# A change to a kernel

A Trainium2 kernel in raw Bass. Each change is traced through the code before it is run; then its result is given, and at the end why.

## The inputs

The reference program's inputs, by name, type and shape:

~~~text
L0_attn_x: float32 [4, 512, 128]
L0_attn_norm_w: float32 [128]
L0_attn_Wq: float32 [128, 128]
L0_attn_Wk: float32 [128, 128]
L0_attn_Wv: float32 [128, 128]
L0_attn_Wbeta: float32 [8, 128]
L0_attn_bbeta: float32 [8]
L0_attn_Wig: float32 [8, 128]
L0_attn_big: float32 [8]
L0_attn_Wog: float32 [8, 128]
L0_attn_bog: float32 [8]
L0_attn_Wout: float32 [128, 128]
L0_attn_bout: float32 [128]
L0_ffn_weight: float32 [128, 128]
L0_ffn_aux_weight1: float32 [128, 128]
L0_ffn_aux_weight2: float32 [128, 128]
L0_ffn_bias: float32 [128]
L1_attn_weight: float32 [2048, 128]
L1_ffn_router_w: float32 [128, 8]
L1_ffn_router_b: float32 [8]
L1_ffn_w1: float32 [8, 128, 512]
L1_ffn_b1: float32 [8, 512]
L1_ffn_w2: float32 [8, 512, 128]
L1_ffn_b2: float32 [8, 128]
L1_ffn_game_emb: float32 [8, 128]
L2_attn_w_qkv: float32 [128, 384]
L2_attn_wo: float32 [128, 128]
L2_attn_lambda_q1: float32 [8]
L2_attn_lambda_q2: float32 [8]
L2_attn_lambda_k1: float32 [8]
L2_attn_lambda_k2: float32 [8]
L2_attn_norm_w: float32 [16, 8]
L2_ffn_router_w: float32 [8, 128]
L2_ffn_w1: float32 [8, 128, 512]
L2_ffn_w2: float32 [8, 512, 128]
L3_attn_Wq: float32 [128, 128]
L3_attn_Wk: float32 [128, 128]
L3_attn_Wv: float32 [128, 128]
L3_attn_norm_w: float32 [8, 16]
L3_attn_Wo: float32 [128, 128]
L3_attn_bo: float32 [128]
L3_attn_diff_weight: float32 []
L3_ffn_gate_w: float32 [128, 8]
L3_ffn_w1: float32 [8, 128, 64]
L3_ffn_w2: float32 [8, 64, 128]
L3_ffn_w3: float32 [8, 128, 64]
~~~

## The kernel

This version passes the check below. Parts that the changes do not touch are left out, as marked.

~~~python
from contextlib import ExitStack
import numpy as np
import concourse.bass as bass
from concourse import mybir
F32 = mybir.dt.float32
I32 = mybir.dt.int32
U32 = mybir.dt.uint32
BF16 = mybir.dt.bfloat16
ALU = mybir.AluOpType
ACT = mybir.ActivationFunctionType
AX = mybir.AxisListType.X
P = 128
B, L, C = 4, 512, 128
NT = B * L // P
TB = L // P
LN_EPS = 1e-5
E = 8
HI = 512
IT = HI // P
H3 = 64
NH0, DH0 = 8, 16
# ... lines 22 to 28 stand in the diff
        self.sem = ctx.enter_context(nc.semaphore(name))
        self.start = 0
    def at(self, n):
        return n + self.start
    def credit(self, eng):
        eng.sem_inc(self.sem, 1)
        self.start += 1
    def passed(self, n):
        self.start += n
# ... lines 38 to 40 left out
    def link(self, ins):
        self.n += 1
        ins.then_inc(self.counted.sem, 1)
        self.eng.wait_ge(self.counted.sem, self.counted.at(self.base + self.n))
def constants():
    r = np.arange(P)
    c = {"ident": np.eye(P, dtype=np.float32)}
    c["upto"] = (r[:, None] <= r[None, :]).astype(np.float32)
    c["after"] = (r[:, None] > r[None, :]).astype(np.float32)
    c["future"] = np.tile(np.where(r[:, None] > r[None, :], np.float32(NEG), np.float32(0)), (1, 4))
    c["headmask"] = (r[:, None] // DH0 == np.arange(NH0)[None, :]).astype(np.float32)
    c["blockmask"] = (r[:, None] // DH0 == r[None, :] // DH0).astype(np.float32)
    c["quarter"] = (r[:, None] // DH0 % 4 == np.arange(4)[None, :]).astype(np.float32)
    of_head = (np.arange(3 * NH0)[:, None] % NH0 == np.arange(NH0)[None, :]).astype(np.float32)
    c["headrows"] = np.repeat(of_head, P, axis=1)
    half = DH0 // 2
    inv = (1.0 / 10000.0 ** (np.arange(half, dtype=np.float32) / half)).astype(np.float32)
    ang = np.arange(L, dtype=np.float32)[:, None] * inv[None, :]
    cos = np.tile(np.cos(ang), (1, 2 * 2 * NH0)).astype(np.float32)
    sin = np.tile(np.concatenate([-np.sin(ang), np.sin(ang)], axis=1), (1, 2 * NH0)).astype(np.float32)
    c["cos"] = cos.reshape(TB, P, 256).transpose(1, 0, 2).reshape(P, -1)
    c["sin"] = sin.reshape(TB, P, 256).transpose(1, 0, 2).reshape(P, -1)
    c["prefer"] = np.tile((E - np.arange(E)).astype(np.float32), (P, 1))
# ... lines 64 to 72 stand in the diff
        sel = np.zeros((P, group, 4, dv + 1), np.float32)
        for q in range(group):
            for j in range(4):
                at = 32 * j + 16 * q
                sel[at:at + dv + 1, q, j] = np.eye(dv + 1, dtype=np.float32)
        c[f"sel{kind}"] = sel.reshape(P, group * 4 * (dv + 1))
    return c
# ... lines 80 to 96 left out
class Kernel:
    def __init__(self, nc, ctx, a, out):
# ... lines 99 to 102 left out
        sb = self.sb
        self.X = sb("X", [P, NT, C])
        self.N = sb("N", [P, NT, C])
# ... lines 106 to 111 left out
        self.psum = ctx.enter_context(nc.psum_tensor("psum", [P, 8, 512], F32))
        self.banks = [self.psum[:, i, :] for i in range(8)]
# ... lines 114 to 123 left out
        self.fixed = self.semaphore_of("da_fixed")
# ... lines 125 to 131 left out
        self.ahead = {n: self.semaphore_of(f"ahead_{n}") for n in "turned columns".split()}
        self.ahead["scored"] = self.semaphore_of("route_scored")
        names = "fresh stats moments variance root shift rows rows_act turned ready".split()
        self.norm = {n: self.semaphore_of(f"norm_{n}") for n in names}
    def sb(self, name, shape, dt=F32, ctx=None):
        return (ctx or self.ctx).enter_context(self.nc.sbuf_tensor(name, shape, dt))
# ... lines 138 to 140 left out
    def dram(self, name, shape):
        if name not in self.drams:
            self.drams[name] = self.nc.dram_tensor(name, shape, F32).ap()
        return self.drams[name]
# ... lines 145 to 197 left out
    def store_batch(self, sp, b):
        t = slice(b * TB, (b + 1) * TB)
        sp.dma_start(self.out[:, t, :], self.X[:, t, :]).then_inc(self.semaphore_of("stored").sem, 16)
    def store(self):
        stored = self.semaphore_of("stored")
        with self.nc.Block() as block:
            @block.sync
            def _(sp):
                sp.dma_start(self.out, self.X[:]).then_inc(stored.sem, 16)
                sp.wait_ge(stored.sem, 16)
    def moments(self, dve, b):
        S = self.norm
# ... lines 210 to 215 left out
        S = self.norm
# ... lines 217 to 221 left out
        S = self.norm
# ... lines 223 to 228 left out
    def parts_of(self, kind):
        if kind not in self.parts:
            self.parts[kind] = self.nc.dram_tensor(f"parts{kind}", (2, B, 8, P, L), BF16).ap()
# ... lines 232 to 235 left out
    def store_fixed(self, sp, kind, FIX):
        sp.wait_ge(self.fixed_set.sem, self.fixed_set.at(1))
        for b in range(B):
            for s in range(2):
                sp.dma_start(self.parts_of(kind)[s, b, 6:].rearrange("c p t -> p c t"),
                             FIX[:, s].unsqueeze(1).broadcast_to([P, 2, L])).then_inc(self.fixed.sem, 16)
# ... lines 242 to 247 left out
        S, banks = self.ahead, self.banks
# ... lines 249 to 268 left out
        S = self.ahead
# ... lines 270 to 276 left out
        S, rs = self.norm, self.rs
# ... lines 278 to 282 left out
    def norm_all_rows(self, act):
        S, rs = self.norm, self.rs
        self.norm_root(act)
        act.wait_ge(S["shift"].sem, S["shift"].at(1))
        for b in range(B):
# ... lines 288 to 290 left out
            last.then_inc(S["rows"].sem, 1)
    def norm_rows_passed(self):
        S = self.norm
# ... lines 294 to 296 left out
    def norm_rows(self, dve):
        S, rs = self.norm, self.rs
# ... lines 299 to 301 left out
        for b in range(B):
# ... lines 303 to 305 left out
            ins.then_inc(S["rows"].sem, 1)
# ... lines 307 to 312 left out
        S, rs = self.norm, self.rs
# ... lines 314 to 318 left out
        S = self.norm
# ... lines 320 to 328 left out
        S = self.norm
# ... lines 330 to 333 left out
    def norm_rows_done(self, eng, b):
        S = self.norm
        eng.wait_ge(S["rows"].sem, S["rows"].at(b + 1))
# ... lines 337 to 341 left out
        S = self.norm
# ... lines 343 to 368 left out
        w, banks, X = self.f0w, self.banks, self.X
# ... lines 370 to 449 left out
    def gla(self):
        nc, a, X, nT, banks, psum = self.nc, self.a, self.X, self.nT, self.banks, self.psum
        stage = ExitStack()
        def sb(name, shape, dt=F32):
            return self.sb(f"g_{name}", shape, dt, stage)
# ... lines 455 to 478 left out
        HS = sb("HS", [P, 2, P])
# ... lines 480 to 492 left out
        M = sb("M", [P, B, C])
# ... lines 494 to 500 left out
        S = {n: self.semaphore_of(f"gla_{n}") for n in names + loop_names}
        with nc.Block() as block:
            @block.sync
            def _(sp):
                if not fetched:
                    self.load_gla(sp)
                sp.wait_ge(S["split"].sem, 1)
# ... lines 508 to 541 left out
            def _(act):
# ... lines 543 to 547 left out
                act.activation(Z[:, 3], Z[:, 3], ACT.Ln, bias=1.0).then_inc(S["exps"].sem, 1)
# ... lines 549 to 556 left out
            def _(dve):
# ... lines 558 to 581 left out
                dve.tensor_tensor(CP[:, 2], CR[:, 0], CP[:, 1], ALU.subtract).then_inc(S["split"].sem, 1)
# ... lines 583 to 612 left out
        with nc.Block() as block:
# ... lines 614 to 620 left out
            def _(pool):
                def stage_tile(it):
                    need(pool, "proj", it, -1)
                    pool.tensor_copy(HS[:, it.p, :], nT[:, bass.ds(it.column, P)]).then_inc(S["tile"].sem, 1)
# ... lines 625 to 643 left out
            def _(pe):
# ... lines 645 to 674 left out
                def mixed(it):
# ... lines 676 to 678 left out
                    for g in range(4):
                        pe.matmul(banks[7][32 * g:32 * g + 32, 0:P], M[:, it.b, 32 * g:32 * g + 32], QE[:, it.p],
# ... lines 681 to 687 left out
                    last.then_inc(S["mixed"].sem, 1)
# ... lines 689 to 696 left out
                def step(c, b, first, last):
# ... lines 698 to 706 left out
                    mixed(now)
# ... lines 708 to 718 left out
            def _(act):
                act.preload_act_table(ACT.Exp)
                def decay(it):
                    need(act, "expo", it, 1)
                    need(act, "attn", it, -3)
                    for h in range(NH0):
                        last = act.activation(D[:, it.b, h * P:(h + 1) * P], banks[1 + h // 4][:, h % 4 * P:(h % 4 + 1) * P],
                                              ACT.Exp, bias=NCUM[:, bass.ds(it.tile, 1), h].rearrange("p o -> p o"))
# ... lines 727 to 731 left out
                def take_y(it):
                    need(act, "mixed", it, 1)
# ... lines 734 to 749 left out
            def _(dve):
                def early(it):
# ... lines 752 to 755 left out
                    angles = bass.ds(it.angles, 2 * C)
# ... lines 757 to 778 left out
                def state(it):
                    need(dve, "masked", it, 1)
                    dve.scalar_tensor_tensor(out=M[:, it.b, :], in0=M[:, it.b, :], scalar=MD[:, bass.ds(it.tile, 1)],
                                             in1=UM[:], op0=ALU.mult, op1=ALU.add).then_inc(S["state"].sem, 1)
                def residual(it):
                    need(dve, "outp", it, 1)
                    xt = X[:, bass.ds(it.tile, 1)].rearrange("p o c -> p (o c)")
# ... lines 786 to 816 left out
    def moe(self, kind):
        nc, a, X, N, nT, rt, banks = self.nc, self.a, self.X, self.N, self.nT, self.rt, self.banks
        one, K = kind == 1, kind
        M = K * NT
        R = SLOT_TILES[kind]
        AHEAD, DEEP = 12, 5
        TURNS, UPS = 5, 2 if one else 3
        XS, HS, YS = 6, UPS + 1, 12
        IN_FLIGHT, OUT_FLIGHT = 6, 4
        stage = ExitStack()
        def sb(name, shape, dt=F32):
            return self.scratch(f"m_{name}", shape, dt, stage)
        fixed = sb("fixed", [P, FIXED[kind]])
# ... lines 830 to 833 left out
        OH = sb("OH", [P, E, M], BF16)
        RESET = sb("RESET", [P, E, M], BF16)
        UPCOUNT = sb("UPCOUNT", [P, E, M], BF16)
# ... lines 837 to 842 left out
        UNTIL = sb("UNTIL", [P, E])
        BASE = sb("BASE", [P, E])
        POS = sb("POS", [P, E, M])
        PSUM = sb("PSUM", [P, M])
        PI = sb("PI", [P, 3, M], I32)
        PF = sb("PF", [P, 2, M])
        EQ = sb("EQ", [P, M, R], BF16)
# ... lines 850 to 856 stand in the diff
        EIDI = sb("EIDI", [P, R], I32)
        W = sb("W", [P, DEEP, HI])
        DOWN = sb("DOWN", [P, E, HI])
        XG = sb("XG", [P, AHEAD, P])
        XT = sb("XT", [P, XS, P])
        H = sb("H", [P, HS, IT * P])
        Y = sb("Y", [P, YS, P])
# ... lines 864 to 866 left out
        YB = [N[:]] + ([] if one else [sb("YB", [P, NT, C])[:]])
        aux = [(fixed[:], f"fixed{kind}"), (UPTO[:], "upto")]
        if one:
            b1 = sb("b1", [P, E, IT])
            b2 = sb("b2", [P, NT * P])
            game = sb("game", [P, E])
            TB1 = sb("TB1", [P, R, IT, E])
            B1 = sb("B1", [P, R, IT])
            TG = sb("TG", [P, R, E])
            GAME = sb("GAME", [P, 2, R])
# ... lines 877 to 890 stand in the diff
        resident = self.semaphore_of("moe_resident")
        gathered = [self.semaphore_of(f"moe_gathered{i}") for i in range(IN_FLIGHT)]
        scattered = [self.semaphore_of(f"moe_scattered{i}") for i in range(OUT_FLIGHT)]
        weights = [self.semaphore_of(f"moe_weights{i}") for i in range(DEEP)]
        back = [self.semaphore_of(f"moe_back{b}") for b in range(B)]
# ... lines 896 to 902 stand in the diff
        counts = {}
        up_banks = [banks[i] for i in (2, 3, 4, 7)[:UPS + 1]]
        def turn_at(r):
            return banks[r % 2][:, 0:P]
        def down_at(r):
            return banks[5 + r % 2][:, 0:P]
        with nc.Block() as block:
            @block.sync
            def _(sp):
# ... lines 912 to 921 stand in the diff
                    self.store_fixed(sp, 2, FIX)
                sp.wait_ge(S["experts"].sem, S["experts"].at(1))
                for r in range(R):
                    e = sp.value_load(EIDI[0:1, r:r + 1], min_val=0, max_val=E - 1)
                    if r >= DEEP:
                        sp.wait_ge(S["up"].sem, S["up"].at(r - DEEP + 1))
                    sp.dma_start(W[:, r % DEEP, :], w[bass.ds(e, 1), :, 0:HI].rearrange("e p n -> p (e n)")
                                 ).then_inc(weights[r % DEEP].sem, 16)
                for i in range(OUT_FLIGHT):
# ... lines 931 to 937 stand in the diff
            @block.gpsimd
            def _(pool):
# ... lines 940 to 945 stand in the diff
                    if r >= AHEAD:
                        pool.wait_ge(S["turned"].sem, S["turned"].at(r - AHEAD + 1))
# ... lines 948 to 964 stand in the diff
                for r in range(R):
                    scatter(r)
                    if r + AHEAD < R:
                        gather(r + AHEAD)
            @block.tensor
            def _(pe):
                def turn(r):
                    pe.wait_ge(gathered[r % IN_FLIGHT].sem, gathered[r % IN_FLIGHT].at(16 * (r // IN_FLIGHT + 1)))
                    if r >= 2:
                        pe.wait_ge(S["xt"].sem, S["xt"].at(r - 1))
                    pe.transpose(turn_at(r), XG[:, r % AHEAD, :], self.ident[:]).then_inc(S["turned"].sem, 1)
# ... lines 976 to 986 left out
                def down(r, e):
# ... lines 988 to 992 left out
                    for it in range(IT):
                        last = pe.matmul(down_at(r), H[:, r % HS, it * P:(it + 1) * P], DOWN[:, bass.ds(e, 1), it * P:(it + 1) * P].rearrange("p e n -> p (e n)"),
                                         start=(it == 0), stop=(it == IT - 1))
                    last.then_inc(S["down"].sem, 1)
                def bias(b):
                    if b == 0:
                        pe.wait_ge(S["chosen_t"].sem, S["chosen_t"].at(2))
                    if b:
                        pe.wait_ge(S["added"].sem, S["added"].at(b))
                    pe.matmul(banks[7], OHT[:], b2[:, b * L:(b + 1) * L], start=True, stop=True
                              ).then_inc(S["bias"].sem, 1)
# ... lines 1004 to 1007 left out
                pe.wait_ge(S["constants"].sem, S["constants"].at(2))
                pe.wait_ge(S["chosen"].sem, S["chosen"].at(1))
                pe.matmul(banks[1][:, M * E:(M + 1) * E], ONESB[:], UPCOUNT[:, :, M - 1], start=True, stop=True)
                pe.matmul(banks[1][:, 0:M * E], ONESB[:], UPCOUNT[:].rearrange("p e m -> p (e m)"), start=True, stop=False)
                pe.matmul(banks[1][:, 0:M * E], UPTOB[:], OH[:].rearrange("p e m -> p (e m)"), start=False, stop=True
                          ).then_inc(S["ranked"].sem, 1)
                if one:
                    pe.matmul(banks[7][:, 0:P], OH[:].rearrange("p e m -> p (e m)"), self.identb[:],
                              start=True, stop=True).then_inc(S["chosen_t"].sem, 1)
                pe.wait_ge(S["placed"].sem, S["placed"].at(1))
                for m in range(M):
                    pe.wait_ge(S["spread"].sem, S["spread"].at(m + 1))
                    last = pe.matmul(banks[2][:, 0:2 * R], OHS[:, m, :], RHS[:, m].rearrange("p a r -> p (a r)"),
                                     start=(m == 0), stop=(m == M - 1))
                last.then_inc(S["inverted"].sem, 1)
                pe.wait_ge(S["experts"].sem, S["experts"].at(1))
# ... lines 1024 to 1033 left out
                for r in range(R):
                    if r + TURNS < R:
                        turn(r + TURNS)
                    if r + UPS < R:
                        up(r + UPS)
                    down(r, of)
                    if r + 1 < R:
                        of = expert(r + 1)
                    if one and r in (2, 4, 6, 8):
                        bias((2, 4, 6, 8).index(r))
                if self.routes:
                    unread(3, 12)
                    for i in range(OUT_FLIGHT):
                        pe.wait_ge(scattered[i].sem, scattered[i].at(16 * len(range(i, R, OUT_FLIGHT))))
# ... lines 1048 to 1052 left out
            def _(act):
# ... lines 1054 to 1060 left out
                else:
                    act.wait_ge(S["chosen_t"].sem, S["chosen_t"].at(1))
                    act.activation(OHT[:], banks[7][:, 0:P], ACT.Copy).then_inc(S["chosen_t"].sem, 1)
                act.preload_act_table(ACT.Gelu)
                for r in range(R):
                    act.wait_ge(S["up"].sem, S["up"].at(r + 1))
                    if r >= HS:
                        act.wait_ge(S["down"].sem, S["down"].at(r - HS + 1))
                    if one:
                        if r == 0:
                            act.wait_ge(S["tabled"].sem, S["tabled"].at(1))
                        for it in range(IT):
                            s = slice(it * P, (it + 1) * P)
                            last = act.activation(H[:, r % HS, s], up_banks[r % len(up_banks)][:, s], ACT.Gelu, bias=B1[:, r, it:it + 1])
# ... lines 1075 to 1078 left out
                if not one:
                    for b in range(B):
                        act.wait_ge(back[b].sem, back[b].at(32))
                        if b == 0:
                            act.wait_ge(S["weighed"].sem, S["weighed"].at(1))
                        for t in range(b * TB, (b + 1) * TB):
                            last = act.activation(YB[1][:, t, :], YB[1][:, t, :], ACT.Copy, scale=CW[:, 1, t:t + 1])
                        last.then_inc(S["mixed"].sem, 1)
# ... lines 1087 to 1093 left out
            def _(dve):
# ... lines 1095 to 1097 left out
                def over(col):
                    return col.unsqueeze(2).broadcast_to(s3)
                def best_of(values, value, into):
                    ch.link(dve.tensor_reduce(value, values, AX, ALU.max))
                    ch.link(dve.tensor_tensor(tie, values, over(value), ALU.is_equal))
                    ch.link(dve.tensor_tensor(tie, tie, self.prefer[:].unsqueeze(1).broadcast_to(s3), ALU.mult))
                    ch.link(dve.tensor_reduce(best[:, :, 0], tie, AX, ALU.max))
                    return dve.tensor_tensor(into, tie, over(best[:, :, 0]), ALU.is_equal)
# ... lines 1106 to 1109 left out
                ch.link(dve.tensor_tensor(logits, banks[2][:, 0:NT * E].rearrange("p (t e) -> p t e", e=E),
                                          over(self.rs[:, 2, :]), ALU.mult))
# ... lines 1112 to 1114 left out
                else:
# ... lines 1116 to 1118 left out
                    ch.link(best_of(v, CS[:, 1], oh[:, NT:M, :]))
                dve.wait_ge(S["constants"].sem, S["constants"].at(1))
                dve.tensor_tensor_scan(UPCOUNT[:].rearrange("p e m -> p (e m)"), RESET[:].rearrange("p e m -> p (e m)"),
                                       OH[:].rearrange("p e m -> p (e m)"), 0.0, ALU.mult, ALU.add
                                       ).then_inc(S["chosen"].sem, 1)
                if not one:
                    dve.tensor_tensor(best[:, :, 0], CS[:, 1], CS[:, 0], ALU.subtract)
                    dve.tensor_tensor(v, logits, over(CS[:, 0]), ALU.subtract).then_inc(S["shifted"].sem, 1)
                dve.wait_ge(small.sem, small.at(16 * len(aux)))
                dve.tensor_copy(COLS[:], const["cols"])
                dve.wait_ge(S["ranked"].sem, S["ranked"].at(1))
                dve.wait_ge(S["chosen"].sem, S["chosen"].at(1))
                count = banks[1][:, M * E:(M + 1) * E]
                rank = banks[1][:, 0:M * E].rearrange("p (e m) -> p e m", e=E)
                tri = const["tri"].rearrange("p (a b) -> p a b", a=E)
                ch.link(dve.tensor_tensor(GT[:], count.unsqueeze(2).broadcast_to([P, E, 16]),
                                          const["over"].unsqueeze(1).broadcast_to([P, E, 16]), ALU.is_gt))
                ch.link(dve.tensor_reduce(TILES[:], GT[:], AX, ALU.add))
                ch.link(dve.tensor_tensor(TRI[:], TILES[:].unsqueeze(1).broadcast_to([P, E, E]), tri, ALU.mult))
                ch.link(dve.tensor_reduce(FROM[:], TRI[:], AX, ALU.add))
                dve.tensor_tensor(UNTIL[:], FROM[:], TILES[:], ALU.add)
                ch.link(dve.tensor_scalar(BASE[:], FROM[:], float(P), -1.0, ALU.mult, ALU.add))
                ch.link(dve.tensor_tensor(POS[:], rank, BASE[:].unsqueeze(2).broadcast_to([P, E, M]), ALU.add))
# ... lines 1142 to 1146 left out
                ch.link(dve.tensor_copy(PF[:], PI[:, 1:3]))
                ch.link(dve.tensor_tensor(EQ[:], PF[:, 0].unsqueeze(2).broadcast_to([P, M, R]),
                                          const["slots"].unsqueeze(1).broadcast_to([P, M, R]), ALU.is_equal))
                dve.tensor_tensor(RHS[:, :, 0, :], EQ[:], const["tile"].unsqueeze(2).broadcast_to([P, M, R]), ALU.mult)
                dve.tensor_scalar(RHS[:, :, 1, :], EQ[:], const["row"], None, ALU.mult).then_inc(S["placed"].sem, 1)
                for m in range(M):
# ... lines 1153 to 1166 stand in the diff
                dve.tensor_scalar(EIDI[:], EID[:], float(E - 1), None, ALU.min).then_inc(S["experts"].sem, 1)
                if not one:
                    z, second, total = best[:, :, 2], best[:, :, 1], best[:, :, 3]
                    dve.wait_ge(S["powered"].sem, S["powered"].at(1))
                    ch.link(dve.tensor_reduce(z, e, AX, ALU.add))
                    ch.link(dve.reciprocal(CS[:, 0], z))
# ... lines 1173 to 1176 left out
                    dve.tensor_tensor(CW[:], CS[:], best[:, :, 5].unsqueeze(1).broadcast_to([P, 2, NT]), ALU.mult
                                      ).then_inc(S["weighed"].sem, 1)
                if one:
                    is_of = AFTER[:, 1]
                    ch.link(dve.tensor_tensor(is_of, FROM[:].unsqueeze(1).broadcast_to(sr),
                                              const["slots"].unsqueeze(2).broadcast_to(sr), ALU.is_le))
                    ch.link(dve.tensor_tensor(is_of, AFTER[:, 1], AFTER[:, 0], ALU.subtract))
                    dve.tensor_tensor(TG[:], is_of, game[:].unsqueeze(1).broadcast_to(sr), ALU.mult)
                    ch.link(dve.tensor_tensor(TB1[:], is_of.unsqueeze(2).broadcast_to([P, R, IT, E]),
                                              b1[:].rearrange("p e n -> p n e").unsqueeze(1).broadcast_to([P, R, IT, E]),
# ... lines 1187 to 1200 left out
                def y(r):
                    dve.wait_ge(S["down"].sem, S["down"].at(r + 1))
                    if r >= YS:
                        before = r - YS
                        dve.wait_ge(scattered[before % OUT_FLIGHT].sem,
                                    scattered[before % OUT_FLIGHT].at(16 * (before // OUT_FLIGHT + 1)))
                    dve.tensor_scalar(Y[:, r % YS, :], down_at(r), 0.5 if one else 1.0, None, ALU.mult
                                      ).then_inc(S["y"].sem, 1)
                def add_bias(b):
                    t = slice(b * TB, (b + 1) * TB)
                    dve.wait_ge(S["bias"].sem, S["bias"].at(b + 1))
                    dve.scalar_tensor_tensor(out=X[:, t, :], in0=banks[7].rearrange("p (t c) -> p t c", t=TB),
                                             scalar=0.5, in1=X[:, t, :], op0=ALU.mult, op1=ALU.add
                                             ).then_inc(S["added"].sem, 1)
                for r in range(TURNS):
                    xt(r)
                for r in range(R):
                    if r + TURNS < R:
# ... lines 1219 to 1222 left out
                if one:
                    dve.wait_ge(S["added"].sem, S["added"].at(B))
                for b in range(B):
# ... lines 1226 to 1231 left out
                    if not one:
                        ch.link(ins)
                        dve.wait_ge(S["mixed"].sem, S["mixed"].at(b + 1))
                        ins = dve.tensor_tensor(X[:, t, :], YB[1][:, t, :], X[:, t, :], ALU.add)
                    ins.then_inc(fresh.sem, 1)
                    if b:
                        dve.wait_ge(fresh.sem, fresh.at(b))
                        self.moments(dve, b - 1)
                dve.wait_ge(fresh.sem, fresh.at(B))
                self.moments(dve, B - 1)
                self.spread_of(dve)
# ... lines 1243 to 1255 stand in the diff
        self.ahead_passed()
        fresh.passed(B)
        if fix_now:
            self.fixed_set.passed(1)
        resident.passed(16 * E)
        for i in range(IN_FLIGHT):
            gathered[i].passed(16 * len(range(i, R, IN_FLIGHT)))
        for i in range(OUT_FLIGHT):
            scattered[i].passed(16 * len(range(i, R, OUT_FLIGHT)))
        for i in range(DEEP):
            weights[i].passed(16 * len(range(i, R, DEEP)))
        for b in range(B):
            back[b].passed(16 * K)
        if one:
            S["tabled"].passed(1)
            S["chosen_t"].passed(2)
            S["bias"].passed(B)
            S["added"].passed(B)
        else:
            S["shifted"].passed(1)
            S["powered"].passed(1)
            S["mixed"].passed(B)
            S["weighed"].passed(1)
        stage.close()
    def ffn3(self):
        nc, X, nT, cw, rt, rs, banks = self.nc, self.X, self.nT, self.cw, self.rt, self.rs, self.banks
# ... lines 1282 to 1297 left out
        S = {n: self.semaphore_of(f"f3_{n}") for n in "cols ct parts expand z tanh h".split()}
        S |= {n: self.semaphore_of(f"moe_{n}") for n in ("spread", "constants")}
        S |= {"proj": self.semaphore_of("moe_up"), "out": self.semaphore_of("moe_down"), "x": self.semaphore_of("gla_x")}
        S |= {n: self.semaphore_of(f"route_{n}") for n in ("step", "shifted", "powered")}
        stored = self.semaphore_of("stored")
# ... lines 1303 to 1305 left out
        with nc.Block() as block:
            @block.sync
            def _(sp):
# ... lines 1309 to 1312 left out
                if self.last:
# ... lines 1314 to 1316 left out
                    sp.wait_ge(stored.sem, stored.at(16 * B))
            @block.gpsimd
            def _(pool):
                pool.wait_ge(weights.sem, 48)
                pool.tensor_copy(SELB[:], self.f3sel[:]).then_inc(S["constants"].sem, 1)
# ... lines 1322 to 1324 left out
            def _(pe):
# ... lines 1326 to 1333 left out
                def columns(b):
# ... lines 1335 to 1338 left out
                    last.then_inc(S["cols"].sem, 1)
# ... lines 1340 to 1349 left out
                def down(b, t):
# ... lines 1351 to 1370 left out
                pe.wait_ge(S["constants"].sem, S["constants"].at(1))
# ... lines 1372 to 1375 left out
                for u in range(U):
# ... lines 1377 to 1379 left out
                    if u >= IT:
                        down(u // IT - 1, u % IT)
                for t in range(TB):
                    down(B - 1, t)
            @block.scalar
            def _(act):
# ... lines 1386 to 1394 left out
                def take(b):
                    act.wait_ge(S["cols"].sem, S["cols"].at(b + 1))
# ... lines 1397 to 1418 left out
            def _(dve):
                ch = Chain(dve, S["step"])
                s3 = [P, NT, E]
                v, e, best, tie, logits, second, chosen, rest = (rt[:, k] for k in range(8))
                def over(col):
# ... lines 1424 to 1430 left out
                def routed():
# ... lines 1432 to 1440 left out
                    dve.tensor_tensor(v, logits, over(best[:, :, 0]), ALU.subtract).then_inc(S["shifted"].sem, 1)
# ... lines 1442 to 1518 left out
    def diff_attention(self, kind):
        nc, a, X, N, nT, psum, banks = self.nc, self.a, self.X, self.N, self.nT, self.psum, self.banks
        width, dims = {2: (32, 4), 3: (64, 8)}[kind]
        slots = P // width
        stacks = 4 // slots
        per_b = 8 // stacks
        items = B * per_b
        rows = 6 * dims
# ... lines 1527 to 1534 left out
        def sb(name, shape, dt=F32):
            return self.sb(f"{name}_{kind}", shape, dt, stage)
# ... lines 1537 to 1576 left out
        S = {n: self.semaphore_of(f"at_{n}") for n in names}
# ... lines 1578 to 1582 left out
        fixed = self.fixed
# ... lines 1584 to 1623 left out
        def where(n, j):
            b, g = divmod(n, per_b)
            slot = j % slots
            rows = slice(slot // half_slots * 64, slot // half_slots * 64 + 64)
# ... lines 1628 to 1633 left out
        with nc.Block() as block:
            @block.sync
            def _(sp):
                done = ("qk_high", "qk_mid", "qk_low")
                load(sp)
                for b in range(B):
# ... lines 1640 to 1646 left out
                    if b == 0:
                        sp.wait_ge(fixed.sem, fixed.at(32 * B))
# ... lines 1649 to 1666 left out
            def _(pe):
# ... lines 1668 to 1700 left out
                def place(n, s):
# ... lines 1702 to 1709 left out
                    last.then_inc(S["placed"].sem, 1)
# ... lines 1711 to 1730 left out
                def gather(u):
# ... lines 1732 to 1737 left out
                    last.then_inc(S["gathered"].sem, 1)
# ... lines 1739 to 1784 left out
            def _(act):
# ... lines 1786 to 1800 left out
                def shift(n, s):
                    act.wait_ge(S["placed"].sem, S["placed"].at(stacks * n + s + 1))
# ... lines 1803 to 1806 left out
                def take(u):
                    act.wait_ge(S["value"].sem, S["value"].at(GROUP * (u + 1)))
                    if u:
                        act.wait_ge(S["gathered"].sem, S["gathered"].at(u))
# ... lines 1811 to 1832 left out
                act.wait_ge(fixed.sem, fixed.at(32 * B))
# ... lines 1834 to 1861 left out
            def _(dve):
                mixed = Chain(dve, S["mixed"])
# ... lines 1864 to 1877 left out
                def keep(u):
                    b, g = divmod(u, per_bg)
                    dve.wait_ge(S["gathered"].sem, S["gathered"].at(u + 1))
# ... lines 1881 to 1914 left out
                if kind == 2:
# ... lines 1916 to 1923 left out
                    dve.tensor_scalar(NW[:], NW[:], 0.2, None, ALU.mult).then_inc(S["weighed"].sem, 1)
                else:
# ... lines 1926 to 1929 left out
                    dve.tensor_scalar(BO[:], BO[:], MIX[:, 1:2], None, ALU.mult).then_inc(S["weighed"].sem, 1)
# ... lines 1931 to 1953 left out
            def _(pool):
# ... lines 1955 to 1958 left out
                def negate(n):
                    pool.wait_ge(S["reduced"].sem, at8("reduced", n, 7))
                    if n:
                        pool.wait_ge(S["placed"].sem, S["placed"].at(stacks * n))
                    nm = NM[:].rearrange("p t (j w) -> p t j w", w=width)
                    pool.tensor_copy(nm[:, :, :, rows], MAXI[:, n % 2]).then_inc(S["high_neg"].sem, 1)
# ... lines 1965 to 1982 left out
                def bias(b):
                    s = slice(b * TB, (b + 1) * TB)
                    pool.wait_ge(S["weighed"].sem, S["weighed"].at(1))
# ... lines 1986 to 2007 left out
                if kind == 2:
                    pool.wait_ge(S["weighed"].sem, S["weighed"].at(1))
# ... lines 2010 to 2044 left out
    def attention1(self):
        nc, a, X, N, nT, psum, banks = self.nc, self.a, self.X, self.N, self.nT, self.psum, self.banks
        slots, width, rows = 2, 64, 48
        per_b = NH1 // slots
        items = B * per_b
        copies = (((0, (0, 1, 2)), (1, (3, 5)), (2, (4,))), ((0, (2, 3, 4)), (1, (1, 5)), (2, (0,))))
        stage = ExitStack()
        def sb(name, shape, dt=F32):
            return self.sb(f"{name}_1", shape, dt, stage)
# ... lines 2054 to 2065 left out
        S = {n: self.semaphore_of(f"at_{n}") for n in names}
# ... lines 2067 to 2091 left out
        with nc.Block() as block:
# ... lines 2093 to 2120 left out
            def _(pe):
# ... lines 2122 to 2151 left out
                def gather(n, j):
# ... lines 2153 to 2160 left out
                    last.then_inc(S["gathered"].sem, 1)
# ... lines 2162 to 2189 left out
            def _(act):
# ... lines 2191 to 2199 left out
                def exp(n, i):
                    kt, j = divmod(i, slots)
                    if i == 0 and n >= 2:
                        act.wait_ge(S["value"].sem, at2("value", n - 2, 1))
                        act.wait_ge(S["inverted"].sem, S["inverted"].at(n - 1))
# ... lines 2205 to 2237 left out
            def _(dve):
# ... lines 2239 to 2243 left out
                def invert(n):
# ... lines 2245 to 2247 left out
                    dve.reciprocal(INV[:, n % 2], SUMS[:, n % 2]).then_inc(S["inverted"].sem, 1)
                def take(n, j):
                    dve.wait_ge(S["value"].sem, at2("value", n, j))
                    if n:
                        dve.wait_ge(S["gathered"].sem, at2("gathered", n - 1, j))
                    dve.tensor_copy(OT[:, j, :], banks[4 + j]).then_inc(S["taken"].sem, 1)
                def join(n, j):
                    dve.wait_ge(S["gathered"].sem, at2("gathered", n, j))
                    dve.wait_ge(S["inverted"].sem, S["inverted"].at(n + 1))
# ... lines 2257 to 2312 left out
    def attention_out(self, kind, ON, WO, MIX, EX, RM, G):
        nc, X, banks = self.nc, self.X, self.banks
        fresh = self.norm["fresh"]
        step, sqrt_in, sqrt_out, ready, proj, turned, taken = (
            self.semaphore_of(f"out_{n}") for n in "step sqrt_in sqrt_out ready proj turned taken".split())
# ... lines 2318 to 2397 left out
def everywhere(v):
    return np.ascontiguousarray(np.broadcast_to(np.asarray(v).reshape(1, -1), (P, np.asarray(v).size)))
def layout(i):
# ... lines 2401 to 2414 left out
    for n in (1, 2):
        down = i[f"L{n}_ffn_w2"].reshape(E, IT, P, C).transpose(0, 2, 1, 3).reshape(E, P, IT * C)
# ... lines 2417 to 2449 left out
~~~

## The check

Each version is built for the chip and then run in the instruction-level simulator with its race detector on. The run must end, and the outputs must be finite and agree with the reference within bounds. A version can fail by a data race, a semaphore race, a deadlock, NaN or inf, wrong values, a read of memory that it has not written, or a refusal by the build. The simulator fills memory that was never written with NaN and refuses most reads of bytes that still belong to an earlier tile.

## Change 1, to the kernel above

~~~diff
--- before.py
+++ after.py
@@ -22,7 +22,7 @@
 NH1 = 16
 SM_SCALE = 8 ** -0.5
 SLOT_TILES = {1: NT + E - 1, 2: 2 * NT + E - 1}
-FIXED = {k: 16 + E * E + P + k * NT + 1 + 2 * n for k, n in SLOT_TILES.items()}
+FIXED = {k: 16 + E * E + P + k * NT + 1 + n for k, n in SLOT_TILES.items()}
 NEG = -1e30
 class Signal:
     def __init__(self, nc, ctx, name):
@@ -64,9 +64,8 @@
     for k, n in SLOT_TILES.items():
         m = k * NT
         cols = [128.0 * np.arange(16), (np.arange(E)[None, :] < np.arange(E)[:, None]).reshape(-1), np.arange(P),
-                1.0 + np.arange(m)]
-        per_row = [r[:, None], (m + 1 + np.arange(n))[None, :] * P + r[:, None]]
-        c[f"fixed{k}"] = np.concatenate([everywhere(np.concatenate(cols))] + per_row + [everywhere(np.arange(n))],
+                np.arange(m) - float(P)]
+        c[f"fixed{k}"] = np.concatenate([everywhere(np.concatenate(cols)), r[:, None], everywhere(np.arange(n))],
                                         axis=1).astype(np.float32)
     c["f3sel"] = np.repeat(np.tile(np.eye(E, dtype=np.float32), (3, 1)), H3, axis=1)
     for kind, dv, group in ((2, 8, 2), (3, 16, 1)):
@@ -850,7 +849,7 @@
         RHS = sb("RHS", [P, M, 2, R], BF16)
         OHS = sb("OHS", [P, M, P], BF16)
         LOW = sb("LOW", [P, R])
-        SLOT = sb("SLOT", [P, 3, R])
+        SLOT = sb("SLOT", [P, 2, R])
         ROWS = sb("ROWS", [P, 2, R], I32)
         AFTER = sb("AFTER", [P, 2, R, E])
         EID = sb("EID", [P, R])
@@ -877,14 +876,14 @@
             OHT = sb("OHT", [P, P])
             aux += [(b1[:], "b1"), (b2[:], "b2"), (game[:], "game")]
         small = self.semaphore_of("stage_load")
-        rows_dram = self.dram("rows", ((1 + NT) * P, C))
-        y_dram = self.dram(f"y{kind}", ((1 + M + R) * P, C))
+        rows_dram = self.dram("rows", (NT * P, C))
+        y_dram = self.dram(f"y{kind}", (M * P, C))
         def load(sp):
             for dst, name in aux:
                 sp.dma_start(dst, a[name]).then_inc(small.sem, 16)
         fresh = self.norm["fresh"]
         names = ("chosen ranked placed spread inverted indexed experts tabled turned xt up gelu "
-                 "down y chosen_t bias added mixed weighed constants").split()
+                 "down y chosen_t bias added mixed weighed constants cleared").split()
         S = {n: self.semaphore_of(f"moe_{n}") for n in names}
         S |= {n: self.semaphore_of(f"route_{n}") for n in ("step", "shifted", "powered")}
         stored = self.semaphore_of("moe_stored")
@@ -896,7 +895,7 @@
         w = a[f"w_{kind}"]
         at = 0
         const = {}
-        for name, n in (("over", 16), ("tri", E * E), ("cols", P), ("tile", M), ("row", 1), ("spare", R), ("slots", R)):
+        for name, n in (("over", 16), ("tri", E * E), ("cols", P), ("tile", M), ("row", 1), ("slots", R)):
             const[name] = fixed[:, at:at + n]
             at += n
         s3, sr = [P, NT, E], [P, R, E]
@@ -912,10 +911,8 @@
                 load(sp)
                 for b in range(B):
                     sp.wait_ge(self.norm["rows"].sem, self.norm["rows"].at(b + 1))
-                    sp.dma_start(rows_dram[(1 + b * TB) * P:(1 + (b + 1) * TB) * P].rearrange("(t p) c -> p t c", p=P),
+                    sp.dma_start(rows_dram[b * TB * P:(b + 1) * TB * P].rearrange("(t p) c -> p t c", p=P),
                                  N[:, b * TB:(b + 1) * TB, :]).then_inc(stored.sem, 16)
-                    if b == 0:
-                        sp.dma_start(rows_dram[0:P], N[:, 0, :]).then_inc(stored.sem, 16)
                 for e in range(E):
                     sp.dma_start(DOWN[:, e, :], w[e, :, HI:2 * HI]).then_inc(resident.sem, 16)
                 if fix_now:
@@ -931,7 +928,7 @@
                     sp.wait_ge(scattered[i].sem, scattered[i].at(16 * len(range(i, R, OUT_FLIGHT))))
                 for b in range(B):
                     for k in range(K):
-                        m = 1 + k * NT + b * TB
+                        m = k * NT + b * TB
                         sp.dma_start(YB[k][:, b * TB:(b + 1) * TB, :],
                                      y_dram[m * P:(m + TB) * P].rearrange("(t p) c -> p t c", p=P)
                                      ).then_inc(back[b].sem, 16)
@@ -940,6 +937,7 @@
                 pool.memset(ONESB[:], 1.0)
                 pool.memset(RESET[:, :, 1:M], 1.0)
                 pool.memset(RESET[:, :, 0:1], 0.0).then_inc(S["constants"].sem, 1)
+                pool.memset(XG[:], 0.0).then_inc(S["cleared"].sem, 1)
                 pool.wait_ge(small.sem, small.at(16 * len(aux)))
                 pool.tensor_scalar(UPTOB[:], UPTO[:], 1.0, None, ALU.subtract).then_inc(S["constants"].sem, 1)
                 def gather(r):
@@ -948,17 +946,18 @@
                     if r >= IN_FLIGHT:
                         pool.wait_ge(gathered[r % IN_FLIGHT].sem, gathered[r % IN_FLIGHT].at(16 * (r // IN_FLIGHT)))
                     pool.indirect_dma_start(XG[:, r % AHEAD, :], None, rows_dram,
-                                            bass.IndirectOffsetOnAxis(ap=ROWS[:, 0, r:r + 1].bitcast(U32), axis=0)
-                                            ).then_inc(gathered[r % IN_FLIGHT].sem, 16)
+                                            bass.IndirectOffsetOnAxis(ap=ROWS[:, 0, r:r + 1].bitcast(U32), axis=0),
+                                            bounds_check=NT * P - 1, oob_is_err=False).then_inc(gathered[r % IN_FLIGHT].sem, 16)
                 def scatter(r):
                     pool.wait_ge(S["y"].sem, S["y"].at(r + 1))
                     if r >= OUT_FLIGHT:
                         pool.wait_ge(scattered[r % OUT_FLIGHT].sem, scattered[r % OUT_FLIGHT].at(16 * (r // OUT_FLIGHT)))
                     pool.indirect_dma_start(y_dram, bass.IndirectOffsetOnAxis(ap=ROWS[:, 1, r:r + 1].bitcast(U32), axis=0),
-                                            Y[:, r % YS, :], None).then_inc(scattered[r % OUT_FLIGHT].sem, 16)
+                                            Y[:, r % YS, :], None, bounds_check=M * P - 1, oob_is_err=False).then_inc(scattered[r % OUT_FLIGHT].sem, 16)
                 if fix_now:
                     self.fill_fixed(pool, FIX)
-                pool.wait_ge(stored.sem, stored.at(16 * (B + 1)))
+                pool.wait_ge(stored.sem, stored.at(16 * B))
+                pool.wait_ge(S["cleared"].sem, S["cleared"].at(1))
                 pool.wait_ge(S["indexed"].sem, S["indexed"].at(1))
                 for r in range(AHEAD):
                     gather(r)
@@ -1153,14 +1152,13 @@
                     dve.tensor_scalar(OHS[:, m, :], COLS[:], PF[:, 1, m:m + 1], None, ALU.is_equal
                                       ).then_inc(S["spread"].sem, 1)
                 dve.wait_ge(S["inverted"].sem, S["inverted"].at(1))
-                d, spare, back_by = SLOT[:, 0], SLOT[:, 1], SLOT[:, 2]
-                ch.link(dve.tensor_copy(LOW[:], banks[2][:, R:2 * R]))
+                d, back_by = SLOT[:, 0], SLOT[:, 1]
+                ch.link(dve.tensor_scalar(LOW[:], banks[2][:, R:2 * R], float(P * P), None, ALU.add))
                 ch.link(dve.scalar_tensor_tensor(out=d, in0=banks[2][:, 0:R], scalar=float(P), in1=LOW[:], op0=ALU.mult,
                                                  op1=ALU.add))
-                dve.scalar_tensor_tensor(out=spare, in0=d, scalar=float(P), in1=const["spare"], op0=ALU.is_lt, op1=ALU.mult)
-                ch.link(dve.tensor_scalar(back_by, d, float((1 + NT) * P), -float(NT * P), ALU.is_ge, ALU.mult))
-                dve.tensor_tensor(ROWS[:, 0], d, back_by, ALU.add)
-                dve.tensor_tensor(ROWS[:, 1], d, spare, ALU.add).then_inc(S["indexed"].sem, 1)
+                dve.tensor_copy(ROWS[:, 1], d)
+                ch.link(dve.tensor_scalar(back_by, d, float(NT * P), -float(NT * P), ALU.is_ge, ALU.mult))
+                dve.tensor_tensor(ROWS[:, 0], d, back_by, ALU.add).then_inc(S["indexed"].sem, 1)
                 ch.link(dve.tensor_tensor(AFTER[:, 0], UNTIL[:].unsqueeze(1).broadcast_to(sr),
                                           const["slots"].unsqueeze(2).broadcast_to(sr), ALU.is_le))
                 ch.link(dve.tensor_reduce(EID[:], AFTER[:, 0], AX, ALU.add))
@@ -1243,13 +1241,13 @@
                 counts["step"] = ch.n
         self.ahead["scored"].passed(B)
         S["constants"].passed(2)
-        for n in ("chosen", "ranked", "placed", "inverted", "indexed", "experts"):
+        for n in ("chosen", "ranked", "placed", "inverted", "indexed", "experts", "cleared"):
             S[n].passed(1)
         S["step"].passed(counts["step"])
         S["spread"].passed(M)
         for n in ("turned", "xt", "up", "gelu", "down", "y"):
             S[n].passed(R)
-        stored.passed(16 * (B + 1))
+        stored.passed(16 * B)
         small.passed(16 * len(aux))
         self.norm_rows_passed()
         self.moments_passed()
~~~

### Trace

1. Hunks in order.
 - `FIXED`: one run of `n` columns fewer.
 - `constants()`: "tile" becomes `np.arange(m) - float(P)`, and the "spare" columns go.
 - `SLOT`: `[P, 3, R]` to `[P, 2, R]`.
 - DRAM: `rows` becomes `(NT*P, C)`, `y{kind}` becomes `(M*P, C)`. A semaphore `moe_cleared` is added.
 - The `const` walk loses "spare".
 - sp: row stores start at block 0, the extra store of block 0 goes, and read-back uses `m = k * NT + b * TB`.
 - pool: new memset of XG with a `cleared` increment, `bounds_check`/`oob_is_err=False` on both indirect DMAs, waits `stored.at(16 * B)` and `cleared.at(1)`.
 - dve: new arithmetic for LOW, d and ROWS.
 - Bookkeeping: `cleared` passed by 1, `stored` passed by `16 * B`.

2. Constants layout. The host array is 16 + 64 + 128 + M columns, then one row column, then n slot columns. The walk takes over 16, tri 64, cols 128, tile M, row 1, slots R. For kind 1 both give 16+64+128+16+1+23 = 248, and `FIXED[1]` is the same sum. For kind 2: 16+64+128+32+1+39 = 280 on both sides. The order matches, and no printed line still names `const["spare"]`.

3. Does the negative tile number survive BF16? RHS is BF16 and takes `EQ * tile`. The values are -128..-113 for kind 1 and -128..-97 for kind 2, integers of magnitude at most 128, exact with 8 significant bits. The row values 0..127 are exact too. No valid m makes tile zero.

4. The inversion by hand. OHS is one-hot over position in the slot and EQ over the slot, so an occupied (position, slot) receives one token.
 - Token m=0, row 5: banks[2] holds -128 in column r and 5 in column R+r. LOW = 5 + 16384 = 16389; d = -128*128 + 16389 = 5.
 - Middle, m=15, row 127: d = -113*128 + 16511 = 2047.
 - Kind 2, m=31, row 127: d = -97*128 + 16511 = 4095.
 - Empty position: both sums are 0 and d = 16384.
 All are exact in fp32. The scatter index is d: occupied positions cover 0..M*P-1, empty ones exceed M*P-1 (2047 or 4095).

5. Gather index. `back_by` is -2048 where `d >= NT*P`. Kind 2, d=2048 gives 0 and 4095 gives 2047, the same token's row. Kind 1 never meets the threshold for an occupied place. Empty gives 16384 - 2048 = 14336, above `NT * P - 1 = 2047`. The result is never negative, so the U32 bitcast keeps it above the bound. Both empty indices are therefore dropped with `oob_is_err=False`.

6. DVE ordering. `tensor_copy(ROWS[:, 1], d)` follows the link on d, so d is complete. The Trainium skill warns that the drain does not protect a same-engine read-after-write; `back_by` is linked before `ROWS[:, 0]` reads it, and d is linked before all three of its readers. ROWS[:, 1] carries no increment itself. Could pool see it unfinished? The strict-FIFO VectorE next runs the `back_by` instruction, and its link waits for that completion before `ROWS[:, 0]` starts and later raises `indexed`. The copy is ahead of both, with a whole completed instruction in between. LOW is now a `tensor_scalar` with a single PSUM input and an fp32 SBUF output, legal on VectorE.

7. Are skipped XG rows defined? Writer: `pool.memset(XG[:], 0.0).then_inc(S["cleared"].sem, 1)` covers all 12 slots. First trips: gathers 0..11 are issued after `pool.wait_ge(S["cleared"].sem, S["cleared"].at(1))`, so the memset cannot land on top of gathered data. PE waits on `gathered`, which follows that wait, so its read of a zeroed row is ordered. Middle trip r=12, slot 0: a skipped row keeps gather 0's data or zero, both finite; reuse waits `turned.at(1)`, after PE read slot 0. Last gather, r=22 (kind 1), slot 10, waits `turned.at(11)`. The stale values feed only empty positions: the transpose puts each position in a column, the matmuls carry columns independently, and the scatter drops them.

8. Does the completion count still arrive when every row is dropped, as in a wholly empty trailing slot? The waits are `gathered[...]at(16 * (r // IN_FLIGHT + 1))`. The Trainium skill says all 16 engines post the +1 under SWDGE whatever the shape; about dropped rows in particular it does not say. This stays a residual doubt without a printed line that breaks it.

9. y coverage. Every token's d occurs once per choice, so M*P distinct rows are scattered and no index repeats. Read-back takes rows from `(k*16 + 4b)*128`, four tiles: b=0,k=0 rows 0..511; last b=3,k=1 rows 3584..4095, inside y2. The wait on all `scattered` counts precedes it. No row of y is read unwritten.

10. Row stores and counts. The four stores fill 0..2047, each 512 rows. `stored` gets 64, pool waits 16*4 = 64, and `passed(16 * B)` matches for the next use. The removed store carried no wait of its own; its 16 leaves both sides. `cleared` gets one increment and one `passed`, so the second moe call starts consistent.

11. Early XG memset: could an earlier user still hold those bytes? Formerly XG was first written only after `indexed`. `self.scratch` is left out, so any aliasing cannot be traced; RESET comes from the same helper and is also memset at the head of this block. XG is read only by PE after gathers. The DVE wait for `constants.at(1)` is raised by RESET before this memset, and the second `constants` increment is merely later.

12. Space shrinks: `fixed` and SLOT lose R columns each. One semaphore is added to an unprinted total; nothing printed shows exhaustion.

13. Weighing. Index arithmetic, bounds, counts and orders all close. The riskiest new access is PE's transpose of XG rows that no gather wrote; the memset together with `cleared.at(1)` closes it. What remains is completion of dropped indirect rows and the unseen scratch helper. The forecast is a pass.

Verdict before the run: it passes the check (chance of passing: 84 in 100).

### Result

The version passed the check.

## Why change 1 passed

A near version produced NaN or inf:

~~~text
NonfiniteError: y1 has 16384 nan elements, 25%
~~~

From that version to this one (the hunks that bear on the fault; 8 others are left out):

~~~diff
--- before.py
+++ after.py
@@ -65,7 +65,6 @@
         m = k * NT
         cols = [128.0 * np.arange(16), (np.arange(E)[None, :] < np.arange(E)[:, None]).reshape(-1), np.arange(P),
-                1.0 + np.arange(m)]
-        per_row = [r[:, None], (m + 1 + np.arange(n))[None, :] * P + r[:, None]]
-        c[f"fixed{k}"] = np.concatenate([everywhere(np.concatenate(cols))] + per_row + [everywhere(np.arange(n))],
+                np.arange(m) - float(P)]
+        c[f"fixed{k}"] = np.concatenate([everywhere(np.concatenate(cols)), r[:, None], everywhere(np.arange(n))],
                                         axis=1).astype(np.float32)
     c["f3sel"] = np.repeat(np.tile(np.eye(E, dtype=np.float32), (3, 1)), H3, axis=1)
@@ -878,6 +877,6 @@
             aux += [(b1[:], "b1"), (b2[:], "b2"), (game[:], "game")]
         small = self.semaphore_of("stage_load")
-        rows_dram = self.dram("rows", ((1 + NT) * P, C))
-        y_dram = self.dram(f"y{kind}", ((1 + M + R) * P, C))
+        rows_dram = self.dram("rows", (NT * P, C))
+        y_dram = self.dram(f"y{kind}", (M * P, C))
         def load(sp):
             for dst, name in aux:
@@ -913,8 +912,6 @@
                 for b in range(B):
                     sp.wait_ge(self.norm["rows"].sem, self.norm["rows"].at(b + 1))
-                    sp.dma_start(rows_dram[(1 + b * TB) * P:(1 + (b + 1) * TB) * P].rearrange("(t p) c -> p t c", p=P),
+                    sp.dma_start(rows_dram[b * TB * P:(b + 1) * TB * P].rearrange("(t p) c -> p t c", p=P),
                                  N[:, b * TB:(b + 1) * TB, :]).then_inc(stored.sem, 16)
-                    if b == 0:
-                        sp.dma_start(rows_dram[0:P], N[:, 0, :]).then_inc(stored.sem, 16)
                 for e in range(E):
                     sp.dma_start(DOWN[:, e, :], w[e, :, HI:2 * HI]).then_inc(resident.sem, 16)
@@ -932,5 +929,5 @@
                 for b in range(B):
                     for k in range(K):
-                        m = 1 + k * NT + b * TB
+                        m = k * NT + b * TB
                         sp.dma_start(YB[k][:, b * TB:(b + 1) * TB, :],
                                      y_dram[m * P:(m + TB) * P].rearrange("(t p) c -> p t c", p=P)
@@ -1154,12 +1153,11 @@
                                       ).then_inc(S["spread"].sem, 1)
                 dve.wait_ge(S["inverted"].sem, S["inverted"].at(1))
-                d, spare, back_by = SLOT[:, 0], SLOT[:, 1], SLOT[:, 2]
-                ch.link(dve.tensor_copy(LOW[:], banks[2][:, R:2 * R]))
+                d, back_by = SLOT[:, 0], SLOT[:, 1]
+                ch.link(dve.tensor_scalar(LOW[:], banks[2][:, R:2 * R], float(P * P), None, ALU.add))
                 ch.link(dve.scalar_tensor_tensor(out=d, in0=banks[2][:, 0:R], scalar=float(P), in1=LOW[:], op0=ALU.mult,
                                                  op1=ALU.add))
-                dve.scalar_tensor_tensor(out=spare, in0=d, scalar=float(P), in1=const["spare"], op0=ALU.is_lt, op1=ALU.mult)
-                ch.link(dve.tensor_scalar(back_by, d, float((1 + NT) * P), -float(NT * P), ALU.is_ge, ALU.mult))
-                dve.tensor_tensor(ROWS[:, 0], d, back_by, ALU.add)
-                dve.tensor_tensor(ROWS[:, 1], d, spare, ALU.add).then_inc(S["indexed"].sem, 1)
+                dve.tensor_copy(ROWS[:, 1], d)
+                ch.link(dve.tensor_scalar(back_by, d, float(NT * P), -float(NT * P), ALU.is_ge, ALU.mult))
+                dve.tensor_tensor(ROWS[:, 0], d, back_by, ALU.add).then_inc(S["indexed"].sem, 1)
                 ch.link(dve.tensor_tensor(AFTER[:, 0], UNTIL[:].unsqueeze(1).broadcast_to(sr),
                                           const["slots"].unsqueeze(2).broadcast_to(sr), ALU.is_le))
~~~

The place most easily broken is the agreement between the row numbers and the bounds. With `oob_is_err=False` an index above the bound is dropped silently, so every real token must lie at or below it and only empty places above. `np.arange(m) - float(P)` with `float(P * P)` added into `LOW` numbers tokens 0..M*P-1 and sends empty places to 16384 for the scatter and 14336 for the gather. `m = k * NT + b * TB` reads back the same rows.

The near version already has the bounds `NT * P - 1` and `M * P - 1` (the lines that add them are not among the printed differences, and without a bound no row would be dropped) but keeps `1.0 + np.arange(m)`. For kind 1 its last tile then has indices 16*128 = 2048 to 2175, all above 2047, so those rows are never scattered. Its read-back for b=3 starts at tile 1 + 12 = 13 and covers rows 1664..2175 of `y1`. That is 512*128 = 65536 elements, of which 128*128 = 16384 were never written: the message's count and its 25%. The message names `y1`; that this read-back raised it is likely.

The rule, an index above the bound moves nothing, comes from the code's flag and this message. The kernel before the change kept one-based rows safely because its `rows` and `y{kind}` had room for them, `(1 + NT) * P` and `(1 + M + R) * P` rows, and its indirect DMAs passed no `bounds_check`.

The trace in hindsight. The forecast was right. Steps 4, 5 and 9 decided it: real tokens reach exactly 2047 or 4095, empty places reach 16384 and 14336, and the read-back stays on scattered rows. Step 8 left open whether a transfer with dropped rows still counts to 16; the pass settles that for the simulator only, and a chip is not run. Step 11 rested on the left-out `scratch` helper, and step 12 on an unprinted semaphore total; the pass shows both were accepted. Step 7 correctly found the memset and `cleared` wait protecting skipped `XG` rows, but the near version's message concerns `y1`, so it does not test that memset.

To carry over. When a bound that silently drops rows is added to an indirect DMA, compute the first, last and empty index under the numbering actually in force, and check that every row later read back lies within the bound.
